# A change to a kernel

A Trainium2 kernel in raw Bass. Each change is traced through the code before it is run; then its result is given, and at the end why.

## The inputs

The reference program's inputs, by name, type and shape:

~~~text
x: float32 [625, 512]
src: int32 [20000]
dst: int32 [20000]
edge_type_8: int32 [20000]
L0_gnn_W_self: float32 [512, 512]
L0_gnn_b_self: float32 [512]
L0_gnn_W_rel: float32 [16, 512, 512]
L0_gnn_b_rel: float32 [16, 512]
L0_ffn_router_w: float32 [8, 512]
L0_ffn_router_b: float32 [8]
L0_ffn_fc1_w: float32 [8, 2048, 512]
L0_ffn_fc1_b: float32 [8, 2048]
L0_ffn_fc2_w: float32 [8, 512, 1024]
L0_ffn_fc2_b: float32 [8, 512]
~~~

## The kernel

This version passes the check below. Parts that the changes do not touch are left out, as marked.

~~~python
from contextlib import ExitStack
import concourse.bass as bass
from concourse import mybir
F32 = mybir.dt.float32
F16 = mybir.dt.float16
I32 = mybir.dt.int32
U32 = mybir.dt.uint32
ACT = mybir.ActivationFunctionType
ALU = mybir.AluOpType
AX_X = mybir.AxisListType.X
P = 128
NODES = 625
D = 512
KD = D // P
NT = (NODES + P - 1) // P
PADDED = NT * P
LAST = NODES - (NT - 1) * P
EDGES = 20000
RELS = 8
EXPERTS = 8
HID = 1024
KH = HID // P
EP = 125
EC = EDGES // EP
EDGE_CHUNKS = (EDGES + NT * (P - 1)) // P
COLS_PER_REL = EC // RELS
COLS_PER_TILE = COLS_PER_REL // NT
RING = 20
HALF = RING // 2
SEG = 2 * COLS_PER_REL
TAIL = EDGE_CHUNKS - 4 * SEG
assert TAIL == 1 and SEG == 2 * RING
CH = 1024
REL_CHUNKS = 2
GNN_CHUNKS = REL_CHUNKS * (2 * RELS + 1)
SLOTS = 12
COUNTS = 400
RAW = 4
PASSES = (2 * NODES + EXPERTS * P) // P
BIAS2_BANKS = (2, 3, 4, 5, 7)
SX = 64.0
SW = 64.0
SH = 64.0
SA = 16.0
LN_EPS = 1e-5
def build(nc, x, src, dst, rel, gnn_w, b_self, b_rel, router_w, router_b, ffn_w, fc1_b, fc2_b, out):
    with ExitStack() as ctx:
        def sb(name, shape, dt):
            return ctx.enter_context(nc.sbuf_tensor(name, shape, dt))
        def sem(name):
            return ctx.enter_context(nc.semaphore(name))
        x_sb = sb("x_sb", [P, NT, D], F32)
        xT_hi = sb("xT_hi", [P, KD, PADDED], F16)
        xT_lo = sb("xT_lo", [P, KD, PADDED], F16)
        w_raw = sb("w_raw", [P, RAW, CH], F32)
        w_hi = sb("w_hi", [P, SLOTS, CH], F16)
        w_lo = sb("w_lo", [P, SLOTS, CH], F16)
        def self_sb(t):
            return (w_hi[:, KH + t, :] if t < 4 else w_lo[:, KH, :]).bitcast(F32)
        scratch = sb("scratch", [P, 2 * NT * 1024 + (RING + 1) * 1024 + 20 * 456 + (SEG + 1) * P], F16)
        cut = [0]
        def part(cols):
            cut[0] += cols
            return scratch[:, cut[0] - cols:cut[0]]
        rows_out = part(2 * NT * 1024).rearrange("p (q t c) -> p q t c", q=2, t=NT)
        gathered = part((RING + 1) * 1024).rearrange("p (s c) -> p s c", c=1024)
        sort_hot = part(20 * 456).rearrange("p (s c) -> p s c", c=456)
        countT = sort_hot[:, 0:3, :].rearrange("p s c -> p (s c)")[0:2 * RELS, 0:2 * PADDED].bitcast(F32)
        dest_hot = part((SEG + 1) * P).rearrange("p (s c) -> p s c", c=P)
        cut[0] = 2 * NT * 1024
        def edge_part(rows, dt):
            return part(2 * rows * EC).bitcast(dt).rearrange("p (n c) -> p n c", c=EC)
        edge_in = edge_part(3, I32)
        edge_t = edge_part(2, I32)
# ... lines 75 to 83 left out
        cut[0] = 0
        w_hi2 = part(SLOTS * CH).rearrange("p (s c) -> p s c", s=SLOTS)
        w_lo2 = part(SLOTS * CH).rearrange("p (s c) -> p s c", s=SLOTS)
        wset = ((w_hi, w_lo), (w_hi2, w_lo2))
        xr_hi = part(NT * D).rearrange("p (t n) -> p t n", t=NT)
        xr_lo = part(NT * D).rearrange("p (t n) -> p t n", t=NT)
        slot_hot = part(NT * P).rearrange("p (t n) -> p t n", t=NT)
        xg_hi = part(KD * P).rearrange("p (k n) -> p k n", k=KD)
        xg_lo = part(KD * P).rearrange("p (k n) -> p k n", k=KD)
        aT_hi = part(KH * P).rearrange("p (k n) -> p k n", k=KH)
        aT_lo = part(KH * P).rearrange("p (k n) -> p k n", k=KH)
        silu = part(2 * KH * P).bitcast(F32).rearrange("p (k n) -> p k n", k=KH)
        glu = part(2 * KH * P).bitcast(F32).rearrange("p (k n) -> p k n", k=KH)
        acc = part(2 * NT * D).bitcast(F32).rearrange("p (t n) -> p t n", t=NT)
        y_sb = part(2 * D).bitcast(F32)
        cwT = part(2 * PADDED).bitcast(F32)[0:EXPERTS, :]
        in_pass = part(2 * NT * EXPERTS * NT).bitcast(F32)\
            .rearrange("p (c e t) -> p c e t", c=NT, e=EXPERTS)
        xn = sb("xn", [P, 2, D], F32)
        b_rel_sb = sb("b_rel_sb", [2 * RELS, D], F32)
        rel_hot = sb("rel_hot", [P, 2, EDGE_CHUNKS, RELS], F16)
        count = sb("count", [P, NT, 2 * RELS], F32)
        b_self_row = w_lo[:, KH + 1, :].bitcast(F32)
        ident = sb("ident", [P, P], F32)
        zeros = sb("zeros", [P, D], F16)
        iota_f = sb("iota_f", [P, 176], F32)
        iota_h = sb("iota_h", [P, 176], F16)
        iota_i = sb("iota_i", [P, 176], I32)
        before = sb("before", [P, P], F32)
        ones = sb("ones", [P, EC], F32)
        stats = sb("stats", [P, NT, 6], F32)
        mv = sb("mv", [P, NT, 2], F32)
        rstd = sb("rstd", [P, NT], F32)
        std = sb("std", [P, NT], F32)
        packed = sb("packed", [P, 2, EC, 2], F16)
        packed_pair = packed[:, :, :, :].rearrange("p l c v -> p (l c v)").bitcast(F32)
        part_sum = sb("part_sum", [P, 2, NT], F32)
# ... lines 121 to 134 left out
        ring_idx = sb("ring_idx", [P, RING + 1], U32)
        rw_raw = sb("rw_raw", [P, KD * EXPERTS], F32)
        rw_hi = sb("rw_hi", [P, KD * EXPERTS], F16)
        rw_lo = sb("rw_lo", [P, KD * EXPERTS], F16)
        rb_row = sb("rb_row", [P, EXPERTS], F32)
        logits = sb("logits", [P, NT, EXPERTS], F32)
        top = sb("top", [P, NT, 8], F32)
        top_i = sb("top_i", [P, NT, 8], U32)
        top_if = sb("top_if", [P, NT, 8], F32)
        soft = sb("soft", [P, 4, NT], F32)
        valid = sb("valid", [P, NT], F32)
        hot1 = sb("hot1", [P, NT, EXPERTS], F32)
        hot2 = sb("hot2", [P, NT, EXPERTS], F32)
        mask = sb("mask", [P, NT, EXPERTS], F32)
        cum = sb("cum", [P, NT, EXPERTS], F32)
        pos = sb("pos", [P, NT, EXPERTS], F32)
        cw_a = sb("cw_a", [P, NT, EXPERTS], F32)
        cw = sb("cw", [P, NT, EXPERTS], F32)
        np_f = sb("np_f", [P, EXPERTS], F32)
        np_i = sb("np_i", [P, EXPERTS], I32)
        end_f = sb("end_f", [P, EXPERTS], F32)
        first_f = sb("first_f", [P, EXPERTS], F32)
        plan_i = sb("plan_i", [1, EXPERTS, 2], I32)
        y_row = sb("y_row", [P, 2, NT], F32)
        y_idx = sb("y_idx", [P, 2, NT], U32)
        b1 = sb("b1", [P, EXPERTS * 2 * KH], F32)
        b1_s = sb("b1_s", [P, EXPERTS * 2 * KH], F32)
        b2 = sb("b2", [EXPERTS, D], F32)
        ps = ctx.enter_context(nc.psum_tensor("ps", [P, 8, 512], F32))
        ps_flat = ps[:, :, :].rearrange("p b n -> p (b n)")
        rows_dram = nc.dram_tensor("rows_dram", [2 * RELS * PADDED, 2 * D], F16, kind="Internal").ap()
        y_dram = nc.dram_tensor("y_dram", [(PASSES + NT - 1) * P, D], F32, kind="Internal").ap()
        rows_by_rel = rows_dram.rearrange("(r t p) c -> p r t c", p=P, t=NT)
        s_x = sem("x_loaded")
        s_xpad = sem("x_pad_zeroed")
        s_edges = sem("edges_loaded")
        s_small = sem("small_loaded")
        s_raw = [sem(f"w_raw_loaded{s}") for s in range(RAW)]
        s_const = sem("consts_ready")
        s_pool = sem("pool_chain")
        s_dve = sem("dve_chain")
        s_var = sem("var_ready")
# ... lines 177 to 205 left out
        s_gnn = sem("gnn_out_ready")
        s_lg = sem("logits_ready")
        s_dif = sem("top_diff_ready")
        s_exp = sem("top_exp_ready")
        s_cw = sem("cw_ready")
        s_cwt = sem("cw_transposed")
        s_cwc = sem("cwT_copied")
        s_b2 = sem("bias2_summed")
        s_acc = sem("acc_started")
        s_cum = sem("expert_counts_ready")
        s_epre = sem("expert_prefix_done")
        s_plan = sem("passes_planned")
        s_xrh = sem("xr_hi_ready")
        s_xrl = sem("xr_lo_ready")
        s_slot = sem("slot_hot_ready")
        s_disp = sem("tokens_brought")
        s_xgh = sem("xg_hi_ready")
        s_xgl = sem("xg_lo_ready")
        s_fc1 = sem("fc1_group_done")
        s_silu = sem("silu_ready")
        s_glu = sem("glu_ready")
        s_ahi = sem("a_hi_ready")
        s_alo = sem("a_lo_ready")
        s_fc2 = sem("fc2_done")
        s_y = sem("y_ready")
        s_yst = sem("y_stored")
        s_yfree = sem("y_free")
        s_turn = sem("turn")
        s_yzero = sem("y_dram_zeroed")
        s_ygat = [sem(f"y_gathered{t}") for t in range(NT)]
        s_done = sem("tile_done")
# ... lines 237 to 241 left out
        def pairs(eng, expert):
            with eng.Fori(0, EXPERTS // 2 - 1) as i:
                expert(2 * i, 0, False)
                expert(2 * i + 1, 1, False)
            expert(EXPERTS - 2, 0, False)
            expert(EXPERTS - 1, 1, True)
        def plan_of(kind, e):
            _, (first, count) = nc.values_load_multi_w_load_instructions(
                plan_i[0:1, bass.ds(e, 1), :].rearrange("p e n -> p (e n)"), engines=[kind],
                min_val=0, max_val=PASSES - 1)
            return first, count
        def passes(eng, kind, e, do):
            first, count = plan_of(kind, e)
            do(e, 0, first, True)
            with eng.If(count > 1):
                with eng.Fori(1, NT) as c:
                    with eng.If(count > c):
                        do(e, c, first + c, False)
        @block.sync
        def _(sp):
            for n, a in enumerate((src, dst, rel)):
                sp.dma_start(edge_in[0:EP, n, :], a.rearrange("(p c) -> p c", c=EC)).then_inc(s_edges, 16)
            sp.dma_start(x_sb[:, 0:NT - 1, :],
# ... lines 265 to 268 left out
            def load_gnn(chunk, slot):
                sp.dma_start(w_raw[:, slot, :], gnn_w[bass.ds(chunk, 1), :, :].rearrange("a p c -> p (a c)"))\
                    .then_inc(s_raw[slot], 16)
            load_gnn(0, 0)
# ... lines 273 to 284 left out
            def relation(r, q):
                sp.wait_ge(s_wlo, 2 * r + 2)
                load_gnn(2 * r + 2, 2 * (1 - q))
                load_gnn(2 * r + 3, 2 * (1 - q) + 1)
                sp.wait_ge(s_rlo, NT * (r + 1))
                sp.dma_start(rows_by_rel[:, bass.ds(r, 1), :, :].rearrange("p r t c -> p (r t) c"),
                             rows_out[:, q, :, :]).then_inc(s_store[q], 16)
# ... lines 292 to 311 left out
        def _(pool):
            links = [0]
            def link(ins):
                links[0] += 1
                ins.then_inc(s_pool, 1)
                pool.wait_ge(s_pool, links[0])
            link(pool.memset(ident[:, :], 0.0))
            pool.affine_select(out=ident[:, :], in_=ident[:, :], compare_op=ALU.not_equal, fill=1.0, base=0,
# ... lines 320 to 324 left out
            link(pool.tensor_copy(iota_f[:, :], iota_i[:, :]))
            pool.tensor_copy(iota_h[:, :], iota_f[:, :]).then_inc(s_const, 1)
            pool.memset(zeros[:, :], 0.0).then_inc(s_const, 1)
            pool.memset(ones[:, :], 1.0).then_inc(s_const, 1)
# ... lines 329 to 331 left out
            def gather(l, slot):
                pool.indirect_dma_start(gathered[:, slot, :], None, rows_dram[0:(l + 1) * RELS * PADDED, :],
                                        bass.IndirectOffsetOnAxis(ap=ring_idx[:, slot:slot + 1], axis=0))\
                    .then_inc(s_gat[slot], 16)
            def gather_half(l, a, h, batch, summed):
                if summed is not None:
                    pool.wait_ge(s_seg, summed)
                    pool.sem_inc(s_idx, 1)
                at = l * EDGE_CHUNKS + RING * a + HALF * h
                pool.tensor_copy(ring_idx[:, HALF * h:HALF * h + HALF],
                                 row_idx[:, :, :].rearrange("p l c -> p (l c)")[:, bass.ds(at, HALF)])\
                    .then_inc(s_idx, 1)
                pool.wait_ge(s_idx, batch)
                pool.sem_inc(s_pool, 1)
                for s in range(HALF * h, HALF * h + HALF):
                    gather(l, s)
            turns = EDGE_CHUNKS // RING
            for l in range(2):
# ... lines 350 to 353 left out
                for h in range(2):
                    gather_half(l, 0, h, base + (h + 1) * (1 + l), None if l == 0 else
                                EDGE_CHUNKS - TAIL - RING + HALF * (h + 1))
                first = base + 2 * (1 + l)
# ... lines 358 to 362 left out
                    pool.wait_ge(s_seg, EDGE_CHUNKS)
                pool.tensor_copy(ring_idx[:, RING:RING + 1],
                                 row_idx[:, l, EDGE_CHUNKS - 1:EDGE_CHUNKS]).then_inc(s_idx, 1)
                pool.wait_ge(s_idx, first + 4 * (turns - 1) + 1)
                gather(l, RING)
            for n in range(KH, SLOTS):
                pool.wait_ge(s_whi, GNN_CHUNKS + n + 1)
                pool.tensor_scalar(w_raw[:, n % RAW, :], w_raw[:, n % RAW, :], SW, None, ALU.mult)\
                    .then_inc(s_scaled, 1)
                pool.wait_ge(s_scaled, n - KH + 1)
                pool.tensor_tensor(w_lo[:, n, :], w_raw[:, n % RAW, :], w_hi[:, n, :], ALU.subtract)\
                    .then_inc(s_wlo, 1)
            pool.wait_ge(s_yzero, 32)
            pool.wait_ge(s_plan, 1)
            pool.sem_inc(s_yfree, 1)
            def expert(e, parity, last):
                def one(e, c, q, main):
                    pool.wait_ge(s_y, q + 2)
                    pool.sem_inc(s_pool, 1)
                    pool.dma_start(y_dram[bass.ds(q * P, P), :], y_sb).then_inc(s_yst, 16)
                    pool.wait_ge(s_yst, 16 * q + 16)
                    pool.sem_inc(s_yfree, 1)
                passes(pool, mybir.EngineType.Pool, e, one)
            pairs(pool, expert)
            pool.wait_ge(s_wlo, GNN_CHUNKS + EXPERTS * SLOTS)
            for t in range(NT):
                for n in range(2):
                    if t == RAW and n == 0:
                        pool.wait_ge(s_done, 1)
                    pool.indirect_dma_start(w_raw[:, t % RAW, n * D:(n + 1) * D], None, y_dram[0:PASSES * P, :],
                                            bass.IndirectOffsetOnAxis(ap=y_idx[:, n, t:t + 1], axis=0))\
                        .then_inc(s_ygat[t], 16)
        @block.scalar
        def _(act):
            def split_hi(slot, raw, loaded, to=w_hi):
                act.wait_ge(s_raw[raw], loaded)
                act.activation(to[:, slot, :], w_raw[:, raw, :], ACT.Copy, scale=SW).then_inc(s_whi, 1)
            def layer_norm_part(n):
                act.wait_ge(s_var, n + 1)
                act.activation(std[:, :], rstd[:, :], ACT.Sqrt).then_inc(s_std, 1)
                for t in range(NT):
                    act.wait_ge(s_xT, NT * n + t + 1)
                    act.activation(xT_hi[:, :, t * P:(t + 1) * P],
                                   ps[:, 5 + t % 2, :].rearrange("p (k m) -> p k m", k=KD),
                                   ACT.Copy, scale=SX).then_inc(s_xhi, 1)
                    if n == 1:
                        act.activation(xr_hi[:, t, :], xn[:, t % 2, :], ACT.Copy, scale=SX).then_inc(s_xrh, 1)
            layer_norm_part(0)
            split_hi(0, 0, 16)
            split_hi(1, 1, 16)
            act.wait_ge(s_small, 16 * 5)
            act.activation(rw_hi[:, :], rw_raw[:, :], ACT.Copy, scale=SW).then_inc(s_rwh, 1)
            def relation(r, q, i):
                for t in range(NT):
                    if t >= NT - 2:
                        slot = 2 * (1 - q) + t - (NT - 2)
                        if t == NT - 2 and not (isinstance(r, int) and r == 0):
                            act.wait_ge(s_tr, NT * r)
                        split_hi(slot, slot, 16 * (i + 1) + 16 * q)
                    act.wait_ge(s_tr, NT * r + t + 1)
                    if t == 0 and not (isinstance(i, int) and i == 0):
                        act.wait_ge(s_store[q], 16 * i)
                    act.activation(rows_out[:, q, t, 0:D], ps[:, 5 + (q + t) % 2, :], ACT.Copy,
                                   scale=SH / (SX * SW)).then_inc(s_rhi, 1)
            relation(0, 0, 0)
# ... lines 428 to 431 left out
            for t in range(NT):
                act.wait_ge(s_tr, 2 * RELS * NT + t + 1)
                act.activation(self_sb(t), ps[:, 5 + t % 2, :], ACT.Copy, scale=1.0 / (SX * SW))\
                    .then_inc(s_self, 1)
            def split_ffn(e, n, parity):
                used = GNN_CHUNKS // RAW + (1 if n % RAW < GNN_CHUNKS % RAW else 0)
                split_hi(n, n % RAW, 48 * e + 16 * (n // RAW + used + 1), wset[parity][0])
            for j in range(KH):
                split_ffn(0, j, 0)
            layer_norm_part(1)
            for j in range(KH, SLOTS):
                split_ffn(0, j, 0)
            act.wait_ge(s_dif, 1)
            act.activation(soft[:, 1, :], soft[:, 0, :], ACT.Exp).then_inc(s_exp, 1)
            act.wait_ge(s_plan, 1)
            act.sem_inc(s_y, 1)
            def expert(e, parity, last):
                def one(e, c, q, main):
                    split = main and not last
                    act.wait_ge(s_disp, q + 2)
                    act.activation(xg_hi[:, :, :], ps[:, 0, :].rearrange("p (k n) -> p k n", k=KD), ACT.Copy)\
                        .then_inc(s_xgh, 1)
                    for g, chunks in enumerate((range(7), range(7, 11))):
                        for n in chunks if split else ():
                            split_ffn(e + 1, n, 1 - parity)
                        act.wait_ge(s_fc1, 2 * q + g + 1)
                        act.sem_inc(s_turn, 1)
                        for j in range(4 * g, 4 * g + 4):
                            act.activation(silu[:, j, :], ps[:, 2 + 2 * g, (j % 4) * P:(j % 4 + 1) * P], ACT.Silu,
                                           bias=b1[:, bass.ds(2 * KH * e + j, 1)], scale=1.0 / (SX * SW))\
                                .then_inc(s_silu, 1)
                        act.wait_ge(s_glu, 2 * q + g + 1)
                        act.activation(aT_hi[:, 4 * g:4 * g + 4, :], glu[:, 4 * g:4 * g + 4, :], ACT.Copy,
                                       scale=SA / (SX * SW)).then_inc(s_ahi, 1)
                    if split:
                        split_ffn(e + 1, SLOTS - 1, 1 - parity)
                    act.wait_ge(s_yfree, q + 1)
                    act.wait_ge(s_fc2, q + 1)
                    act.activation(y_sb, ps[:, 6, :], ACT.Copy, scale=1.0 / (SA * SW)).then_inc(s_y, 1)
                passes(act, mybir.EngineType.Activation, e, one)
            pairs(act, expert)
        @block.vector
        def _(dve):
            links = [0]
            def link(ins):
                links[0] += 1
                ins.then_inc(s_dve, 1)
                dve.wait_ge(s_dve, links[0])
            def split_lo(slot, raw, hi_count, hi=w_hi, lo=w_lo):
                dve.wait_ge(s_whi, hi_count)
                dve.scalar_tensor_tensor(out=lo[:, slot, :], in0=w_raw[:, raw, :], scalar=SW,
                                         in1=hi[:, slot, :], op0=ALU.mult, op1=ALU.subtract)\
                    .then_inc(s_wlo, 1)
            def layer_norm_part(n):
                for t in range(NT):
# ... lines 487 to 497 left out
                def normalise(t):
                    if t >= 2:
                        dve.wait_ge(s_xT, NT * n + t - 1)
                        if n == 1:
                            dve.wait_ge(s_xrl, t - 1)
                    dve.tensor_scalar(xn[:, t % 2, :], x_sb[:, t, :], mv[:, t, 0:1], rstd[:, t:t + 1],
                                      ALU.subtract, ALU.mult).then_inc(s_xn, 1)
                def low(t):
                    dve.wait_ge(s_xhi, NT * n + t + 1)
                    dve.scalar_tensor_tensor(
                        out=xT_lo[:, :, t * P:(t + 1) * P],
                        in0=ps[:, 5 + t % 2, :].rearrange("p (k m) -> p k m", k=KD), scalar=SX,
                        in1=xT_hi[:, :, t * P:(t + 1) * P], op0=ALU.mult, op1=ALU.subtract)\
                        .then_inc(s_xlo, 1)
                    if n == 1:
                        dve.wait_ge(s_xrh, t + 1)
                        dve.scalar_tensor_tensor(out=xr_lo[:, t, :], in0=xn[:, t % 2, :], scalar=SX,
                                                 in1=xr_hi[:, t, :], op0=ALU.mult, op1=ALU.subtract)\
                            .then_inc(s_xrl, 1)
# ... lines 517 to 525 left out
            E = slice(0, EP)
# ... lines 527 to 584 left out
            def sort_hots(r, t, first):
                if not first:
                    dve.wait_ge(s_sorted, COLS_PER_REL * r + COLS_PER_TILE * (t + 1) - COLS_PER_REL)
                for u in range(COLS_PER_TILE):
                    s = COLS_PER_TILE * t + u
                    col = bass.ds(COLS_PER_REL * r + s, 1)
                    dve.tensor_scalar(sort_hot[E, s, 0:P], iota_h[E, 0:P], pos_lo[E, col], None, ALU.is_equal)
                    dve.tensor_scalar(sort_hot[E, s, P:P + 2 * EDGE_CHUNKS].bitcast(F32), iota_f[E, 0:EDGE_CHUNKS],
                                      pos_hi[E, col], packed_pair[E, col], ALU.is_equal, ALU.mult)\
                        .then_inc(s_hot, 1)
            def dest_hots(l, j, slots):
                for n, s in enumerate(slots):
                    dve.tensor_scalar(dest_hot[:, s, :], iota_h[:, 0:P], dest_f[:, l, bass.ds(j + n, 1)], None,
                                      ALU.is_equal).then_inc(s_dhot, 1)
            def relation(r, q, first, second):
                for t in range(NT):
# ... lines 601 to 689 left out
            for e in range(EXPERTS):
                dve.scalar_tensor_tensor(out=hot1[:, :, e], in0=top_if[:, :, 0], scalar=float(e),
                                         in1=valid[:, :], op0=ALU.is_equal, op1=ALU.mult)
                ins = dve.scalar_tensor_tensor(out=hot2[:, :, e], in0=top_if[:, :, 1], scalar=float(e),
                                               in1=valid[:, :], op0=ALU.is_equal, op1=ALU.mult)
            link(ins)
            link(dve.tensor_tensor(mask[:, :, :], hot1[:, :, :], hot2[:, :, :], ALU.add))
            link(dve.tensor_copy(cum[:, 0, :], mask[:, 0, :]))
            for t in range(1, NT):
                link(dve.tensor_tensor(cum[:, t, :], cum[:, t - 1, :], mask[:, t, :], ALU.add))
            dve.sem_inc(s_cum, 1)
            dve.wait_ge(s_exp, 1)
            link(dve.tensor_scalar(soft[:, 0, :], soft[:, 1, :], 1.0, None, ALU.add))
            link(dve.reciprocal(soft[:, 2, :], soft[:, 0, :]))
            link(dve.tensor_tensor(soft[:, 3, :], soft[:, 1, :], soft[:, 2, :], ALU.mult))
            def by_tile(a):
                return a.rearrange("p (t a) -> p t a", a=1).to_broadcast([P, NT, EXPERTS])
            def by_expert(a):
                return a.rearrange("p (a e) -> p a e", a=1).to_broadcast([P, NT, EXPERTS])
            dve.tensor_tensor(cw_a[:, :, :], hot1[:, :, :], by_tile(soft[:, 2, :]), ALU.mult)
            link(dve.tensor_tensor(cw[:, :, :], hot2[:, :, :], by_tile(soft[:, 3, :]), ALU.mult))
            dve.tensor_tensor(cw[:, :, :], cw[:, :, :], cw_a[:, :, :], ALU.add).then_inc(s_cw, 1)
            dve.wait_ge(s_epre, 1)
            early = ps[:, 7, 0:EXPERTS]
            total = ps[:, 7, 16:16 + EXPERTS]
            link(dve.tensor_scalar(np_f[:, :], total, float(P - 1), None, ALU.add))
            link(dve.tensor_copy(np_i[:, :], np_f[:, :]))
            link(dve.tensor_scalar(np_i[:, :], np_i[:, :], 7, None, ALU.logical_shift_right))
            link(dve.tensor_copy(end_f[:, :], np_i[:, :]))
            link(dve.tensor_scalar(np_f[:, :], end_f[:, :], 1.0, None, ALU.max))
            link(dve.tensor_tensor_scan(end_f[:, :], ones[:, 0:EXPERTS], np_f[:, :], 0.0, ALU.mult, ALU.add))
            dve.tensor_copy(plan_i[:, :, 1], np_f[0:1, :])
            link(dve.tensor_tensor(first_f[:, :], end_f[:, :], np_f[:, :], ALU.subtract))
            dve.tensor_copy(plan_i[:, :, 0], first_f[0:1, :])
            link(dve.tensor_tensor(pos[:, :, :], cum[:, :, :], mask[:, :, :], ALU.subtract))
            link(dve.tensor_tensor(pos[:, :, :], pos[:, :, :], by_expert(early), ALU.add))
            link(dve.scalar_tensor_tensor(out=cum[:, :, :], in0=pos[:, :, :], scalar=1.0, in1=mask[:, :, :],
                                          op0=ALU.add, op1=ALU.mult))
            for c in range(NT):
                ins = dve.tensor_scalar(in_pass[:, c, :, :], cum[:, :, :].rearrange("p t e -> p e t"),
                                        -1.0 - P * c, None, ALU.add)
            link(ins)
            dve.sem_inc(s_plan, 1)
            def rows_of_tokens():
                link(dve.tensor_scalar(np_f[:, :], first_f[:, :], float(P), None, ALU.mult))
                link(dve.tensor_tensor(pos[:, :, :], pos[:, :, :], by_expert(np_f[:, :]), ALU.add))
                link(dve.tensor_tensor(hot1[:, :, :], hot1[:, :, :], pos[:, :, :], ALU.mult))
                link(dve.tensor_tensor(hot2[:, :, :], hot2[:, :, :], pos[:, :, :], ALU.mult))
                dve.tensor_reduce(y_row[:, 0, :], hot1[:, :, :], AX_X, ALU.add)
                link(dve.tensor_reduce(y_row[:, 1, :], hot2[:, :, :], AX_X, ALU.add))
                link(dve.tensor_copy(y_idx[:, :, :], y_row[:, :, :]))
            def expert(e, parity, last):
                def one(e, c, q, main):
                    split = main and not last
                    dve.wait_ge(s_disp, q + 1)
                    for t in range(NT):
                        at = NT * EXPERTS * c + NT * e + t
                        ins = dve.tensor_scalar(
                            slot_hot[:, t, :], iota_h[:, 0:P],
                            in_pass[:, :, :, :].rearrange("p c e t -> p (c e t)")[:, bass.ds(at, 1)], None,
                            ALU.is_equal)
                    ins.then_inc(s_slot, 1)
                    dve.wait_ge(s_disp, q + 2)
                    dve.tensor_copy(xg_lo[:, :, :], ps[:, 1, :].rearrange("p (k n) -> p k n", k=KD))\
                        .then_inc(s_xgl, 1)
                    for g, chunks in enumerate((range(6), range(6, 11))):
                        for n in chunks if split else ():
                            split_next(e, n, parity)
                        for j in range(4 * g, 4 * g + 4):
                            dve.wait_ge(s_silu, KH * q + j + 1)
                            ins = dve.scalar_tensor_tensor(
                                out=glu[:, j, :], in0=ps[:, 3 + 2 * g, (j % 4) * P:(j % 4 + 1) * P],
                                scalar=b1_s[:, bass.ds(2 * KH * e + KH + j, 1)], in1=silu[:, j, :],
                                op0=ALU.add, op1=ALU.mult)
                        ins.then_inc(s_glu, 1)
                        dve.wait_ge(s_ahi, 2 * q + g + 1)
                        dve.scalar_tensor_tensor(out=aT_lo[:, 4 * g:4 * g + 4, :], in0=glu[:, 4 * g:4 * g + 4, :],
                                                 scalar=SA / (SX * SW), in1=aT_hi[:, 4 * g:4 * g + 4, :],
                                                 op0=ALU.mult, op1=ALU.subtract).then_inc(s_alo, 1)
                    if split:
                        split_next(e, SLOTS - 1, parity)
                passes(dve, mybir.EngineType.DVE, e, one)
            def split_next(e, n, parity):
                dve.wait_ge(s_wlo, SLOTS * e + (GNN_CHUNKS + SLOTS + n))
                split_lo(n, n % RAW, SLOTS * e + (GNN_CHUNKS + SLOTS + n + 1), *wset[1 - parity])
            rows_of_tokens()
            pairs(dve, expert)
            dve.wait_ge(s_cwt, 1)
            dve.tensor_copy(cwT[:, 0:4 * P], ps[0:EXPERTS, 0, :])
            dve.tensor_copy(cwT[:, 4 * P:], ps[0:EXPERTS, 1, 0:P]).then_inc(s_cwc, 1)
            for t in range(NT):
                dve.wait_ge(s_b2, t + 1)
                dve.tensor_tensor(acc[:, t, :], ps[:, BIAS2_BANKS[t], :], x_sb[:, t, :], ALU.add).then_inc(s_acc, 1)
            for t in range(NT):
                dve.wait_ge(s_acc, t + 1)
                dve.wait_ge(s_ygat[t], 32)
# ... lines 786 to 794 left out
        def _(pe):
            def product(to, lhs, rhs, terms, skip=False):
                n = 0
                for k in terms:
                    (lh, ll), (rh, rl) = lhs(k), rhs(k)
                    for a, b in ((lh, rh), (lh, rl), (ll, rh)):
                        ins = pe.matmul(to, a, b, start=(n == 0), stop=(n == 3 * len(terms) - 1))
                        n += 1
                return ins
            def layer_norm_part(n):
                for t in range(NT):
                    pe.wait_ge(s_xn, NT * n + t + 1)
                    if t >= 2:
                        pe.wait_ge(s_xlo, NT * n + t - 1)
                    for k in range(KD):
                        ins = pe.transpose(ps[:, 5 + t % 2, k * P:(k + 1) * P], xn[:, t % 2, k * P:(k + 1) * P],
                                           ident[:, :])
                    ins.then_inc(s_xT, 1)
# ... lines 813 to 819 left out
            pe.wait_ge(s_bank, 1)
            def sum_chunk(slot, hot, of, n_gathered, n_hot):
                pe.wait_ge(s_gat[slot], n_gathered)
                pe.wait_ge(s_dhot, n_hot)
                l, j, tile = of
                for part_at in range(2):
                    pe.matmul(ps_flat[:, bass.ds(tile * D, D)], dest_hot[:, hot, :],
                              gathered[:, slot, part_at * D:(part_at + 1) * D], start=False, stop=True,
                              skip_group_check=True)
                pe.matmul(ps_flat[:, bass.ds(tile * (2 * RELS) + (7 * 512 + COUNTS + RELS * l), RELS)],
                          dest_hot[:, hot, :], rel_hot[:, l, bass.ds(j, 1), :].rearrange("p a r -> p (a r)"),
                          start=False, stop=True, skip_group_check=True).then_inc(s_seg, 1)
            def tiles_of(l, j, n):
                _, tiles = nc.values_load_multi_w_load_instructions(
                    bank_i[0:1, l, bass.ds(j, n)], engines=[mybir.EngineType.PE], min_val=0, max_val=NT - 1)
                return [(l, j + u, tile) for u, tile in enumerate(tiles)]
            def relation(r, q, first, second, i=None):
                for t in range(NT):
# ... lines 838 to 844 left out
                    product(ps[:, 5 + (q + t) % 2, :],
                            lambda k: (xT_hi[:, k, t * P:(t + 1) * P], xT_lo[:, k, t * P:(t + 1) * P]),
                            lambda k: (w_hi[:, w(k), (k % 2) * D:(k % 2 + 1) * D],
                                       w_lo[:, w(k), (k % 2) * D:(k % 2 + 1) * D]),
                            range(KD)).then_inc(s_tr, 1)
                    for u in range(COLS_PER_TILE):
                        s = COLS_PER_TILE * t + u
# ... lines 852 to 878 left out
            for t in range(NT):
                if t < 2:
                    pe.wait_ge(s_rlo, 2 * RELS * NT)
                else:
                    pe.wait_ge(s_self, t - 1)
                product(ps[:, 5 + t % 2, :],
                        lambda k: (xT_hi[:, k, t * P:(t + 1) * P], xT_lo[:, k, t * P:(t + 1) * P]),
                        lambda k: (w_hi[:, k // 2, (k % 2) * D:(k % 2 + 1) * D],
                                   w_lo[:, k // 2, (k % 2) * D:(k % 2 + 1) * D]),
                        range(KD)).then_inc(s_tr, 1)
            turns = EDGE_CHUNKS // RING
            with pe.Fori(0, 4) as i:
                for g in range(0, SEG, 4):
                    for s, of in enumerate(tiles_of(1, SEG * i + g, 4), g):
                        sum_chunk(s % RING, s, of, 32 * i + 16 * (turns + s // RING + 1),
                                  SEG * i + (EDGE_CHUNKS + s + 1))
# ... lines 895 to 897 left out
            for t in range(NT):
                to = ps[0:2 * RELS, 5, t * P:(t + 1) * P] if t < 4 else ps[0:2 * RELS, 6, 0:P]
                ins = pe.transpose(to, count[:, t, :], ident[:, :])
            ins.then_inc(s_cntt, 1)
            pe.wait_ge(s_cntc, 1)
# ... lines 903 to 911 left out
            for t in range(NT):
                ins = product(ps[:, 7, t * EXPERTS:(t + 1) * EXPERTS],
                              lambda k: (xT_hi[:, k, t * P:(t + 1) * P], xT_lo[:, k, t * P:(t + 1) * P]),
                              lambda k: (rw_hi[:, k * EXPERTS:(k + 1) * EXPERTS],
                                         rw_lo[:, k * EXPERTS:(k + 1) * EXPERTS]),
                              range(KD))
            ins.then_inc(s_lg, 1)
            pe.wait_ge(s_cum, 1)
            pe.matmul(ps[:, 7, 0:EXPERTS], before[:, :], cum[:, NT - 1, :], start=True, stop=True)
            pe.matmul(ps[:, 7, 16:16 + EXPERTS], ones[:, 0:P], cum[:, NT - 1, :], start=True, stop=True)\
                .then_inc(s_epre, 1)
            pe.wait_ge(s_xrl, NT)
            pe.wait_ge(s_plan, 1)
            pe.sem_inc(s_disp, 1)
            def expert(e, parity):
                wh, wl = wset[parity]
                def one(e, c, q, main):
                    pe.wait_ge(s_slot, q + 1)
                    for n, rows in enumerate((xr_hi, xr_lo)):
                        for k in range(KD):
                            for t in range(NT):
                                ins = pe.matmul(ps[:, n, k * P:(k + 1) * P], rows[:, t, k * P:(k + 1) * P],
                                                slot_hot[:, t, :], start=(t == 0), stop=(t == NT - 1))
                    ins.then_inc(s_disp, 1)
                    pe.wait_ge(s_xgh, q + 1)
                    pe.wait_ge(s_xgl, q + 1)
                    for j in range(KH):
                        if main:
                            pe.wait_ge(s_wlo, SLOTS * e + (GNN_CHUNKS + j + 1))
                        for half_at in range(2):
                            ins = product(
                                ps[:, 2 + 2 * (j // 4) + half_at, (j % 4) * P:(j % 4 + 1) * P],
                                lambda k: tuple(w[:, j, (2 * k + half_at) * P:(2 * k + half_at + 1) * P]
                                                for w in (wh, wl)),
                                lambda k: (xg_hi[:, k, :], xg_lo[:, k, :]), range(KD))
                        if j % 4 == 3:
                            ins.then_inc(s_fc1, 1)
                    pe.wait_ge(s_y, q + 1)
                    for k in range(KH):
                        if k % 4 == 0:
                            pe.wait_ge(s_alo, 2 * q + k // 4 + 1)
                        if main and k % 2 == 0:
                            pe.wait_ge(s_wlo, SLOTS * e + (GNN_CHUNKS + KH + k // 2 + 1))
                        w_h, w_l = (w[:, KH + k // 2, (k % 2) * D:(k % 2 + 1) * D] for w in (wh, wl))
                        for n, (a, b) in enumerate(((aT_hi, w_h), (aT_hi, w_l), (aT_lo, w_h))):
                            ins = pe.matmul(ps[:, 6, :], a[:, k, :], b, start=(k == 0 and n == 0),
                                            stop=(k == KH - 1 and n == 2))
                    ins.then_inc(s_fc2, 1)
                passes(pe, mybir.EngineType.PE, e, one)
# ... lines 961 to 971 left out
def kernel(x, src, dst, edge_type_8, L0_gnn_W_self, L0_gnn_b_self, L0_gnn_W_rel, L0_gnn_b_rel,
# ... lines 973 to 978 left out
    gnn = gnn.reshape(GNN_CHUNKS, P, CH)
    fc1 = np.asarray(L0_ffn_fc1_w).reshape(EXPERTS, 2, KH, P, KD, P).transpose(0, 2, 5, 4, 1, 3)
    fc1 = fc1.reshape(EXPERTS, KH, P, CH)
    fc2 = np.asarray(L0_ffn_fc2_w).transpose(0, 2, 1).reshape(EXPERTS, 4, 2, P, D).transpose(0, 1, 3, 2, 4)
    fc2 = fc2.reshape(EXPERTS, 4, P, CH)
    named = {
        "x": x, "src": src, "dst": dst, "rel": edge_type_8, "gnn_w": gnn,
        "b_self": np.asarray(L0_gnn_b_self)[None], "b_rel": L0_gnn_b_rel,
        "router_w": np.asarray(L0_ffn_router_w).reshape(EXPERTS, KD, P).transpose(2, 1, 0).reshape(P, KD * EXPERTS),
        "router_b": np.asarray(L0_ffn_router_b)[None],
        "ffn_w": np.concatenate([fc1, fc2], axis=1).reshape(EXPERTS * SLOTS, P, CH),
# ... lines 990 to 994 left out
    for name, a in named.items():
        a = np.ascontiguousarray(a)
        arrays[f"in_{name}"] = a
        args.append(nc.dram_tensor(f"in_{name}", a.shape, mybir.dt.from_np(a.dtype), kind="ExternalInput").ap())
    args.append(nc.dram_tensor("out_x", (NODES, D), F32, kind="ExternalOutput").ap())
# ... lines 1000 to 1002 left out
~~~

## The check

Each version is built for the chip and then run in the instruction-level simulator with its race detector on. The run must end, and the outputs must be finite and agree with the reference within bounds. A version can fail by a data race, a semaphore race, a deadlock, NaN or inf, wrong values, a read of memory that it has not written, or a refusal by the build. The simulator fills memory that was never written with NaN and refuses most reads of bytes that still belong to an earlier tile. The race detector takes semaphore waits and drains, with what follows from them, as order. Queue order serves between TensorE's matmuls and transposes, except in the row-tile case below; on another engine it does not order a compute instruction's write after an earlier compute instruction's read, whatever the distance. It also counts as data races, when nothing orders them, two engines on one PSUM bank and 32-partition quadrant, reads included; two matmuls from different row tiles of one tiling mode into one bank and quadrant; and two Pool instructions in which different Q7 cores both read or both write the same 16 partitions, the cores being counted from each operand's start partition. A wait on an engine's compute instruction covers its earlier compute instructions. Most reads of SBUF or PSUM bytes last written under another tensor's name are refused, padding included.

## Change 1, to the kernel above

~~~diff
--- before.py
+++ after.py
@@ -36,6 +36,7 @@
 SLOTS = 12
 COUNTS = 400
 RAW = 4
+NA, NB, NC = 4, 6, 9
 PASSES = (2 * NODES + EXPERTS * P) // P
 BIAS2_BANKS = (2, 3, 4, 5, 7)
 SX = 64.0
@@ -97,9 +98,10 @@
         acc = part(2 * NT * D).bitcast(F32).rearrange("p (t n) -> p t n", t=NT)
         y_sb = part(2 * D).bitcast(F32)
         cwT = part(2 * PADDED).bitcast(F32)[0:EXPERTS, :]
-        in_pass = part(2 * NT * EXPERTS * NT).bitcast(F32)\
-            .rearrange("p (c e t) -> p c e t", c=NT, e=EXPERTS)
+        in_pass = part(2 * (NT + 1) * EXPERTS * NT).bitcast(F32)\
+            .rearrange("p (c e t) -> p c e t", c=NT + 1, e=EXPERTS)
         xn = sb("xn", [P, 2, D], F32)
+        main_hot = [xn[:, n, 0:NT * P // 2].bitcast(F16).rearrange("p (t n) -> p t n", t=NT) for n in range(2)]
         b_rel_sb = sb("b_rel_sb", [2 * RELS, D], F32)
         rel_hot = sb("rel_hot", [P, 2, EDGE_CHUNKS, RELS], F16)
         count = sb("count", [P, NT, 2 * RELS], F32)
@@ -155,6 +157,7 @@
         end_f = sb("end_f", [P, EXPERTS], F32)
         first_f = sb("first_f", [P, EXPERTS], F32)
         plan_i = sb("plan_i", [1, EXPERTS, 2], I32)
+        slot_column = sb("slot_column", [P, 2, NT], F32)
         y_row = sb("y_row", [P, 2, NT], F32)
         y_idx = sb("y_idx", [P, 2, NT], U32)
         b1 = sb("b1", [P, EXPERTS * 2 * KH], F32)
@@ -218,6 +221,10 @@
         s_xrh = sem("xr_hi_ready")
         s_xrl = sem("xr_lo_ready")
         s_slot = sem("slot_hot_ready")
+        s_mslot = sem("main_hot_ready")
+        s_mcol = sem("main_columns_copied")
+        s_col = sem("columns_copied")
+        s_disph = sem("tokens_hi_brought")
         s_disp = sem("tokens_brought")
         s_xgh = sem("xg_hi_ready")
         s_xgl = sem("xg_lo_ready")
@@ -375,8 +382,23 @@
             pool.wait_ge(s_yzero, 32)
             pool.wait_ge(s_plan, 1)
             pool.sem_inc(s_yfree, 1)
+            def slots(to, c, e, n, s_column, made):
+                pool.tensor_copy(slot_column[:, n, :],
+                                 in_pass.rearrange("p c e t -> p (c e t)")
+                                 [:, bass.ds(NT * EXPERTS * c + NT * e, NT)]).then_inc(s_column, 1)
+                pool.wait_ge(s_column, made)
+                pool.sem_inc(s_pool, 1)
+                for t in range(NT):
+                    ins = pool.tensor_scalar(to[:, t, :], iota_h[:, 0:P], slot_column[:, n, t:t + 1],
+                                             None, ALU.is_equal)
+                return ins
             def expert(e, parity, last):
                 def one(e, c, q, main):
+                    pool.wait_ge(s_disp, q + 2)
+                    pool.sem_inc(s_pool, 1)
+                    if main and not last:
+                        slots(main_hot[1 - parity], 0, e + 1, 0, s_mcol, e + 1).then_inc(s_mslot, 1)
+                    slots(slot_hot, c + 1, e, 1, s_col, q + 1).then_inc(s_slot, 1)
                     pool.wait_ge(s_y, q + 2)
                     pool.sem_inc(s_pool, 1)
                     pool.dma_start(y_dram[bass.ds(q * P, P), :], y_sb).then_inc(s_yst, 16)
@@ -448,10 +470,13 @@
             def expert(e, parity, last):
                 def one(e, c, q, main):
                     split = main and not last
-                    act.wait_ge(s_disp, q + 2)
+                    act.wait_ge(s_disph, q + 1)
                     act.activation(xg_hi[:, :, :], ps[:, 0, :].rearrange("p (k n) -> p k n", k=KD), ACT.Copy)\
                         .then_inc(s_xgh, 1)
-                    for g, chunks in enumerate((range(7), range(7, 11))):
+                    act.wait_ge(s_disp, q + 2)
+                    act.activation(xg_lo[:, :, :], ps[:, 1, :].rearrange("p (k n) -> p k n", k=KD), ACT.Copy)\
+                        .then_inc(s_xgl, 1)
+                    for g, chunks in enumerate((range(NA), range(NA, NB))):
                         for n in chunks if split else ():
                             split_ffn(e + 1, n, 1 - parity)
                         act.wait_ge(s_fc1, 2 * q + g + 1)
@@ -463,11 +488,13 @@
                         act.wait_ge(s_glu, 2 * q + g + 1)
                         act.activation(aT_hi[:, 4 * g:4 * g + 4, :], glu[:, 4 * g:4 * g + 4, :], ACT.Copy,
                                        scale=SA / (SX * SW)).then_inc(s_ahi, 1)
-                    if split:
-                        split_ffn(e + 1, SLOTS - 1, 1 - parity)
+                    for n in range(NB, NC if split else 0):
+                        split_ffn(e + 1, n, 1 - parity)
                     act.wait_ge(s_yfree, q + 1)
                     act.wait_ge(s_fc2, q + 1)
                     act.activation(y_sb, ps[:, 6, :], ACT.Copy, scale=1.0 / (SA * SW)).then_inc(s_y, 1)
+                    for n in range(NC, SLOTS if split else 0):
+                        split_ffn(e + 1, n, 1 - parity)
                 passes(act, mybir.EngineType.Activation, e, one)
             pairs(act, expert)
         @block.vector
@@ -725,11 +752,15 @@
             link(dve.tensor_tensor(pos[:, :, :], pos[:, :, :], by_expert(early), ALU.add))
             link(dve.scalar_tensor_tensor(out=cum[:, :, :], in0=pos[:, :, :], scalar=1.0, in1=mask[:, :, :],
                                           op0=ALU.add, op1=ALU.mult))
-            for c in range(NT):
+            for c in range(NT + 1):
                 ins = dve.tensor_scalar(in_pass[:, c, :, :], cum[:, :, :].rearrange("p t e -> p e t"),
                                         -1.0 - P * c, None, ALU.add)
             link(ins)
             dve.sem_inc(s_plan, 1)
+            for t in range(NT):
+                ins = dve.tensor_scalar(main_hot[0][:, t, :], iota_h[:, 0:P], in_pass[:, 0, 0, t:t + 1], None,
+                                        ALU.is_equal)
+            ins.then_inc(s_mslot, 1)
             def rows_of_tokens():
                 link(dve.tensor_scalar(np_f[:, :], first_f[:, :], float(P), None, ALU.mult))
                 link(dve.tensor_tensor(pos[:, :, :], pos[:, :, :], by_expert(np_f[:, :]), ALU.add))
@@ -741,18 +772,7 @@
             def expert(e, parity, last):
                 def one(e, c, q, main):
                     split = main and not last
-                    dve.wait_ge(s_disp, q + 1)
-                    for t in range(NT):
-                        at = NT * EXPERTS * c + NT * e + t
-                        ins = dve.tensor_scalar(
-                            slot_hot[:, t, :], iota_h[:, 0:P],
-                            in_pass[:, :, :, :].rearrange("p c e t -> p (c e t)")[:, bass.ds(at, 1)], None,
-                            ALU.is_equal)
-                    ins.then_inc(s_slot, 1)
-                    dve.wait_ge(s_disp, q + 2)
-                    dve.tensor_copy(xg_lo[:, :, :], ps[:, 1, :].rearrange("p (k n) -> p k n", k=KD))\
-                        .then_inc(s_xgl, 1)
-                    for g, chunks in enumerate((range(6), range(6, 11))):
+                    for g, chunks in enumerate((range(NA), range(NA, NB))):
                         for n in chunks if split else ():
                             split_next(e, n, parity)
                         for j in range(4 * g, 4 * g + 4):
@@ -766,8 +786,8 @@
                         dve.scalar_tensor_tensor(out=aT_lo[:, 4 * g:4 * g + 4, :], in0=glu[:, 4 * g:4 * g + 4, :],
                                                  scalar=SA / (SX * SW), in1=aT_hi[:, 4 * g:4 * g + 4, :],
                                                  op0=ALU.mult, op1=ALU.subtract).then_inc(s_alo, 1)
-                    if split:
-                        split_next(e, SLOTS - 1, parity)
+                    for n in range(NB, SLOTS if split else 0):
+                        split_next(e, n, parity)
                 passes(dve, mybir.EngineType.DVE, e, one)
             def split_next(e, n, parity):
                 dve.wait_ge(s_wlo, SLOTS * e + (GNN_CHUNKS + SLOTS + n))
@@ -926,13 +946,17 @@
             def expert(e, parity):
                 wh, wl = wset[parity]
                 def one(e, c, q, main):
-                    pe.wait_ge(s_slot, q + 1)
+                    if main:
+                        pe.wait_ge(s_mslot, e + 1)
+                    else:
+                        pe.wait_ge(s_slot, q)
+                    hot = main_hot[parity] if main else slot_hot
                     for n, rows in enumerate((xr_hi, xr_lo)):
                         for k in range(KD):
                             for t in range(NT):
                                 ins = pe.matmul(ps[:, n, k * P:(k + 1) * P], rows[:, t, k * P:(k + 1) * P],
-                                                slot_hot[:, t, :], start=(t == 0), stop=(t == NT - 1))
-                    ins.then_inc(s_disp, 1)
+                                                hot[:, t, :], start=(t == 0), stop=(t == NT - 1))
+                        ins.then_inc(s_disp if n else s_disph, 1)
                     pe.wait_ge(s_xgh, q + 1)
                     pe.wait_ge(s_xgl, q + 1)
                     for j in range(KH):
~~~

### Trace

1. The diff, hunk by hunk.
- `NA, NB, NC = 4, 6, 9`: new cut points for the split loops.
- `in_pass`: c-dimension NT to NT+1. `main_hot[n]`: F16 views of `xn[:, n, 0:320]`.
- `slot_column` [P, 2, NT] F32: new.
- Semaphores `s_mslot`, `s_mcol`, `s_col`, `s_disph`: new.
- Pool: a `slots` helper; `one` waits for `s_disp`, then makes next-expert and next-pass hots.
- ACT: `xg_hi` on `s_disph`, `xg_lo` now here, splits re-cut.
- DVE: `in_pass` row 5, first `main_hot[0]`; slot hots and `xg_lo` removed; splits re-cut.
- PE: `s_mslot` for main passes, `s_slot >= q` otherwise; increments per bank.

2. Space. In F16 columns, `in_pass` starts at 24576+5*640+1024+2048+4096+5120+1024+1280. The terms are xr 5120, slot_hot 640, xg 1024, aT 2048, silu and glu 4096, acc 5120, y_sb 1024, cwT 1280: 44928. It now takes 480 instead of 400 and ends at 45408. `scratch` has 10240+21504+9120+5248 = 46112. It fits. `slot_column` adds 40 bytes a partition. The largest row used is c+1 = 5, which DVE writes with `range(NT + 1)`.

3. `main_hot` over `xn`: 320 F32 are 640 F16, so NT*P fits, under the same tensor name. Are the layer-norm readers finished? The tile-4 reads of `xn[:, 0]` are PE's transposes (`s_xT`, then ACT's `s_xhi`, waited in `low`), ACT's `xr_hi` (`s_xrh`, waited) and DVE's own `xr_lo`, which later `link` waits cover. Pool's first write to `main_hot[1]` follows `s_disp >= 2`, and PE waited `s_xrl >= NT` before that. Closed by those waits.

4. `s_mslot` counts. DVE gives 1. PE expert 0 waits 1. Pool, in expert e's main pass, raises it to e+2; PE expert e+1 waits e+2. Expert 3: wait 4, raised in expert 2. Expert 7: wait 8, raised in expert 6, while expert 7 adds none. Pool's first increment follows `s_disp >= 2`, so it cannot meet the wait for 1. The overwritten `main_hot[1 - parity]` was read in expert e-1, and `s_disp >= q+2` is a later PE instruction.

5. `s_slot`. Pool raises it once per pass, to q+1. A non-main pass q needs the hots made in pass q-1, so waiting q is right. Pool's overwrite waits for `s_disp >= q+2`, after PE's reads in pass q. Columns: pass c makes row c+1, the one the next pass needs.

6. PSUM banks 0 and 1. `s_disph` rises after bank 0's groups, and ACT then reads bank 0 while PE writes bank 1. PE returns to either bank in pass q+1, having waited `s_xgh` and `s_xgl` q+1. ACT's writes of xg follow PE increments issued after the preceding fc1. No collision.

7. Removed DVE waits on `s_disp`. What now keeps `split_next` from overwriting low weights that PE read in expert e-1? It waits for `s_whi`, incremented by an ACT activation issued after ACT's `s_disp >= q+2`. The order follows through ACT. `glu` and `aT_lo` reuse is covered by `s_silu`, which descends from `s_fc1` after PE's `s_alo` waits.

8. Deadlock over the new cuts. ACT splits 0..3, then 4..5 after `aT_hi` group 0, 6..8 after group 1, 9..11 after y. DVE splits 0..3, 4..5, then 6..11 after the last `aT_lo`. Chunk 8 in raw slot 0 needs chunk 4 done, which DVE does in group 1; chunk 10 needs chunk 6, which ACT splits first. The y waits on fc2, which needs `aT_lo` only, issued before DVE's tail. The load loop is left out; nothing printed closes a cycle.

9. Pool operands: `tensor_copy` and `tensor_scalar` touch SBUF only, all starting at partition 0, so the same cores serve each. `in_pass` is read after `s_plan`. The copy into `slot_column` is waited for before its readers: `s_mcol >= e+1` or `s_col >= q+1`.

10. Reuse of `slot_column`. Column 0 at expert e+1: its readers in expert e end in the `s_mslot` increment, PE waits on it, and `s_disp` returns that to Pool. Ordered. Column 1: the readers in pass q end in the `s_slot` increment. If pass q+1 is not main, PE waits `s_slot >= q+1` before its dispatch, and Pool's `s_disp >= q+3` covers the readers. If it is main, PE waits only for `s_mslot`, whose Pool instruction precedes those readers.

11. Main passes of experts 1 to 6: `slots(main_hot...)` comes first, and its wait on `s_mcol` names a Pool copy issued after the earlier readers. That wait covers them. Expert 7 has `last` true, so there is no `s_mcol` copy. Sequence on Pool: expert 6's last pass reads `slot_column[:, 1, t:t+1]` five times, then waits `s_y`, stores y, waits `s_yst`; expert 7 waits `s_disp >= q+2` and writes `slot_column[:, 1, :]`.

12. Does any of those waits cover the five readers? `s_y` comes from ACT, whose chain runs through PE, which in main passes never waits on `s_slot`; if expert 6's last pass is c=1, its `s_slot` wait names the set made in the pass before. `s_disp` rests on `s_mslot >= 8`, raised before the readers. `s_yst` is a DMA completion. The GPSIMD page of the Trainium skill says consecutive Pool instructions are no barrier between the Q7 cores, and its DMA page has only a pair of cores generate descriptors; neither says that the store's completion shows that all eight cores finished. This code also waits on `s_idx` between Pool's index copy and its gather, so issue order is not relied on to put a Pool DMA after Pool compute. `pool.sem_inc` is no completion wait either.

13. Forecast. The one unclosed place is expert 7's copy into `slot_column[:, 1, :]`, a write after Pool reads held only by queue order, which the check does not accept. It arises on every schedule, whatever the number of passes. The doubt is whether the detector lets the y store's completion cover earlier Pool instructions; if it does, nothing else printed fails. A data race is the likelier result.

Verdict before the run: it fails with a data race (chance of passing: 42 in 100).

### Result

The version failed with a data race.

~~~text
RaceCondition: Single-core race (core 0)
WRITE(slot_column) without proper synchronization with prior op READ(slot_column) which is Pool instruction #501, but this WRITE is only synchronized with Pool instructions through #500.
Prior Instruction I-951 :  PL TensorScalarPtr out=[dt.float16@scratch_set+29696:[[46112, 128], [1, 128]]] in=[dt.float16@iota_h_set:[[176, 128], [1, 128]], dt.float32@slot_column_set+5:[[10, 128], [1, 1]]] op0=AluOpType.is_equal reverse0=False op1=AluOpType.bypass reverse1=False apply_transpose=False is_tensor_scalar_addr=False is_scalar_tensor_tensor=False is_tensor_tensor_scan=False negate_second_output=False 
Current Instruction I-1000 :  PL TensorCopy out=[dt.float32@slot_column_set+5:[[10, 128], [1, 5]]] in=[dt.float32@scratch_set+22539:[[23056, 128], [1, 5]]]  update:S[columns_copied]++1
~~~

## Trying a fix

Steps 11 to 13 of the trace found it: `slot_column_set+5` is column 1, and the write's source 22539 is F32 start 22464 plus 75, row 1 of expert 7. The read is #501, the covered count #500. Pool must wait for `s_slot`, best right after the readers that raise it.

~~~diff
--- before.py
+++ after.py
@@ -400,4 +400,5 @@
                         slots(main_hot[1 - parity], 0, e + 1, 0, s_mcol, e + 1).then_inc(s_mslot, 1)
                     slots(slot_hot, c + 1, e, 1, s_col, q + 1).then_inc(s_slot, 1)
+                    pool.wait_ge(s_slot, q + 1)
                     pool.wait_ge(s_y, q + 2)
                     pool.sem_inc(s_pool, 1)
~~~

Each pass raises `s_slot` once, so `q + 1` names the last of the five readers and covers the earlier four before any later copy. The next increment follows the wait, and PE's count of `q` is unchanged. Pool waits only for its own issued work, so no cycle arises. Column 0 is already closed through `s_mslot` and `s_disp`. The remaining risk is a second fault hidden behind this one, perhaps in the left-out load loop. Chance of passing: 87 in 100.

The patched version passed the check.

The run confirms that the wait removes the reported race and that no other fault shows in the simulator; the patched version was not run on a chip. The patch cures the fault that the check reports: the order comes from the last reader's completion. It runs in every pass, though the printed waits left only expert 7's copy open. It also orders the y store after the five readers, which the store does not need. No printed place needs the same mending.

## Why change 1 failed

The deciding rule is the check's, confirmed by the message: queue order on Pool does not order a write after an earlier read. Before the change no column was staged: DVE made the hots straight from `in_pass`, which the passes only read.

On a chip, not run, harm is unlikely: every operand starts at partition 0, and the GPSIMD page has each core begin the next instruction after its own share, so each partition's read precedes its overwrite on one core. Only the checker objects.

The trace in hindsight. Steps 11 and 12 decided it.

Step 2 is false in "24576+5*640+1024+2048+4096+5120+1024+1280": that sums to 42368; its `5*640` should be 5120 + 640, giving the 44928 it then uses, so its end of 45408 stands.

Step 8 is false in "which needs `aT_lo` only": PE also waits for `s_y` and, in a main pass, `s_wlo`; those name earlier progress, so no cycle follows.

The result settles step 13's doubt: the y store's completion does not cover earlier Pool compute. Step 8's load loop rested on left-out lines; the patched version's pass shows no deadlock there in the simulator.

To carry over. When an engine other than TensorE reuses a staging buffer, check every trip on which a conditional block is skipped, such as the main pass of the last expert here: a wait inside that block may have been the only one covering the buffer's earlier readers.
